# A change to a kernel

A Trainium2 kernel in Tile for eight cores. Each change is traced through the code before it is run; then its result is given, and at the end why.

## The inputs

From the reference program:

~~~python
kernel_name = 'mk_metaformer_d2_conv_nhwc128_02ee6d'
~~~

The reference program's inputs, by name, type and shape, before any split over the cores:

~~~text
x: bfloat16 [1, 256, 256, 128]
L0_conv_ln_scale: bfloat16 [128]
L0_conv_ln_bias: bfloat16 [128]
L0_conv_Wq: bfloat16 [128, 128]
L0_conv_Wk: bfloat16 [128, 128]
L0_conv_Wv: bfloat16 [128, 128]
L0_conv_Wb: bfloat16 [128, 4]
L0_conv_Wg: bfloat16 [128, 128]
L0_conv_Wo: bfloat16 [128, 128]
L0_ffn_W: bfloat16 [128, 128]
L0_ffn_V: bfloat16 [128, 128]
L0_ffn_gamma: bfloat16 [128]
L0_ffn_beta: bfloat16 [128]
L1_conv_ln_w: bfloat16 [128]
L1_conv_ln_b: bfloat16 [128]
L1_conv_W1: bfloat16 [256, 256]
L1_conv_b1: bfloat16 [256]
L1_conv_W2: bfloat16 [64, 64]
L1_conv_b2: bfloat16 [64]
L1_conv_W3: bfloat16 [4, 4]
L1_conv_b3: bfloat16 [4]
L1_conv_We: bfloat16 [128, 128]
L1_conv_be: bfloat16 [128]
L1_ffn_router_w: bfloat16 [128, 8]
L1_ffn_router_b: bfloat16 [8]
L1_ffn_expert_w: bfloat16 [8, 128, 128]
L1_ffn_expert_b: bfloat16 [8, 128]
~~~

## The kernel

This version passes the check below.

~~~python
from contextlib import ExitStack
from concourse import mybir
import concourse.bass as bass
from concourse.replica_groups import get_cc_xor_peer_info
import numpy as np
F32 = mybir.dt.float32
F16 = mybir.dt.float16
BF = mybir.dt.bfloat16
I32 = mybir.dt.int32
AF = mybir.ActivationFunctionType
OP = mybir.AluOpType
AX = mybir.AxisListType
GRP = [list(range(8))]
FTHR = 0.0
VMAX = 3900.0
CS = 15.8
KW = 8
CL = 16
NCH = 512
NCHS = 512
def input_shard_spec():
    return {"x": (None, ("core_a", "core_b", "hbm"), None, None)}
def _consts():
    g = np.arange(256)
    ah, aw = g // 16, g % 16
    r2 = np.zeros((64, 256), np.float32)
    r2[(ah // 2) * 8 + aw // 2, g] = 1
    k2 = (ah % 2) * 2 + aw % 2
    m2 = (k2[:, None] == k2[None, :]).astype(np.float32)
    r3 = np.zeros((4, 256), np.float32)
    r3[(ah // 8) * 2 + aw // 8, g] = 1
    k3 = (ah % 8) * 8 + aw % 8
    m3 = (k3[:, None] == k3[None, :]).astype(np.float32)
    sel = np.zeros((8, 16), np.float32)
    for r in range(8):
        if r > 0:
            sel[r, r - 1] = 1
            sel[r, 8] = 1
    return r2, m2, r3, m3, sel
class Ker:
    def __init__(self, tc, ins, outs, flag):
        self.tc, self.nc, self.ins, self.out, self.flag = tc, tc.nc, ins, outs[0], flag
        r2n, m2n, r3n, m3n, seln = _consts()
        it = self.nc.inline_tensor
        self.consts = [it(a, name=n) for a, n in ((r2n, "c_r2"), (m2n, "c_m2"), (r3n, "c_r3"), (m3n, "c_m3"), (seln, "c_sel"))]
    def rsqrt(self, pool, v, n, tag):
        nc = self.nc
        yi = pool.tile([128, n], I32, name=tag + "yi")
        nc.vector.tensor_scalar(out=yi[:], in0=v.bitcast(I32), scalar1=1, scalar2=None, op0=OP.logical_shift_right)
        nc.vector.tensor_scalar(out=yi[:], in0=yi[:], scalar1=-1, scalar2=0x5F3759DF, op0=OP.mult, op1=OP.add)
        y = yi[:].bitcast(F32)
        t = pool.tile([128, n], F32, name=tag + "t")
        r = pool.tile([128, n], F32, name=tag + "r")
        for it in range(2):
            nc.vector.tensor_tensor(out=t[:], in0=y, in1=y, op=OP.mult)
            nc.vector.tensor_tensor(out=t[:], in0=t[:], in1=v, op=OP.mult)
            nc.vector.tensor_scalar(out=t[:], in0=t[:], scalar1=-0.5, scalar2=1.5, op0=OP.mult, op1=OP.add)
            nc.vector.tensor_tensor(out=r[:], in0=t[:], in1=y, op=OP.mult)
            y = r[:]
        return r
    def ln_stats(self, pool, src, n, mul, eps, tag):
        nc = self.nc
        st = pool.tile([128, n, 6], F32, name=tag + "st")
        for t in range(n):
            nc.vector.bn_stats(out=st[:, t, :], in_=src[t])
        mean = pool.tile([128, n], F32, name=tag + "mean")
        var = pool.tile([128, n], F32, name=tag + "var")
        d = pool.tile([128, n], F32, name=tag + "d")
        nb = pool.tile([128, n], F32, name=tag + "nb")
        nc.gpsimd.tensor_tensor(out=mean[:], in0=st[:, :, 1], in1=st[:, :, 4], op=OP.add)
        nc.gpsimd.tensor_tensor(out=d[:], in0=st[:, :, 1], in1=st[:, :, 4], op=OP.subtract)
        nc.vector.tensor_tensor(out=var[:], in0=st[:, :, 2], in1=st[:, :, 5], op=OP.add)
        nc.gpsimd.tensor_tensor(out=d[:], in0=d[:], in1=d[:], op=OP.mult)
        nc.vector.tensor_scalar(out=var[:], in0=var[:], scalar1=mul / 128.0, scalar2=eps, op0=OP.mult, op1=OP.add)
        nc.vector.tensor_scalar(out=d[:], in0=d[:], scalar1=0.25 * mul, scalar2=None, op0=OP.mult)
        nc.vector.tensor_tensor(out=var[:], in0=var[:], in1=d[:], op=OP.add)
        nc.gpsimd.tensor_scalar(out=mean[:], in0=mean[:], scalar1=0.5, scalar2=None, op0=OP.mult)
        r = self.rsqrt(pool, var[:], n, tag)
        nc.vector.tensor_tensor(out=nb[:], in0=mean[:], in1=r[:], op=OP.mult)
        nc.vector.tensor_scalar(out=nb[:], in0=nb[:], scalar1=-1.0, scalar2=None, op0=OP.mult)
        return mean, r, nb
    def norm(self, eng, out, in_, mean, r, nb, t):
        nc = self.nc
        if eng in "vp":
            (nc.vector if eng == "v" else nc.gpsimd).tensor_scalar(out=out, in0=in_, scalar1=mean[:, t : t + 1], scalar2=r[:, t : t + 1], op0=OP.subtract, op1=OP.mult)
        else:
            nc.scalar.activation(out=out, in_=in_, func=AF.Identity, scale=r[:, t : t + 1], bias=nb[:, t : t + 1])
    def evac(self, k, out, in_):
        if k % 2 == 0:
            self.nc.vector.tensor_copy(out=out, in_=in_)
        else:
            self.nc.scalar.activation(out=out, in_=in_, func=AF.Copy)
    def run(self, safe):
        tc, nc, ins = self.tc, self.nc, self.ins
        mm = nc.tensor.matmul
        V, S, P = nc.vector, nc.scalar, nc.gpsimd
        d_r2, d_m2, d_r3, d_m3, d_sel = self.consts
        sfx = "_safe" if safe else ""
        pid = nc.sync.partition_id()
        with tc.sbuf_pool(name="cst" + sfx, bufs=1) as cp, tc.sbuf_pool(name="wk" + sfx, bufs=2) as wk, tc.sbuf_pool(name="big" + sfx, bufs=1) as bg:
            stk = ExitStack()
            pp = stk.enter_context(tc.psum_pool(name="ps" + sfx, bufs=2))
            psM = lambda dt=F32, n=512: pp.tile([128, n], dt, name="o", tag="o")
            psO = psM
            psT = lambda dt=F16, n=1024: pp.tile([128, n], dt, name="m", tag="m", bufs=1)
            psG = lambda: pp.tile([128, 512], F32, name="gr", tag="gram", bufs=1)
            psS = lambda: pp.tile([128, 1024], F32, name="s", tag="s")
            x = bg.tile([128, 32, 2, 128], BF, name="x", tag="X")
            xd = ins["x"][0].rearrange("i (p e) c -> p i e c", e=2)
            for g in range(4):
                nc.sync.dma_start(out=x[:, g * 8 : g * 8 + 8], in_=xd[:, g * 8 : g * 8 + 8])
            def load(nm, shape, view=None):
                t = cp.tile(shape, BF, name="ld_" + nm)
                nc.scalar.dma_start(out=t[:], in_=view if view is not None else ins[nm][:, :])
                return t
            def col(nm, n=128):
                t = cp.tile([n, 1], BF, name="ldc_" + nm)
                nc.scalar.dma_start(out=t[:], in_=ins[nm][:].rearrange("(c o) -> c o", o=1))
                f = cp.tile([n, 1], F32, name="ldf_" + nm)
                P.tensor_copy(out=f[:], in_=t[:])
                return t, f
            Wq, Wk, Wv, Wg, Wo = (load("L0_conv_" + n, [128, 128]) for n in ("Wq", "Wk", "Wv", "Wg", "Wo"))
            Wb = load("L0_conv_Wb", [128, 4])
            _, ls = col("L0_conv_ln_scale")
            lb, _ = col("L0_conv_ln_bias")
            Wf = load("L0_ffn_W", [128, 128])
            Vf = load("L0_ffn_V", [128, 128])
            _, gam = col("L0_ffn_gamma")
            _, bet = col("L0_ffn_beta")
            idf = cp.tile([128, 128], F32, name="idf")
            P.memset(idf[:], 1.0)
            P.affine_select(out=idf[:], in_=idf[:], pattern=[[-1, 128]], compare_op=OP.is_equal, fill=0.0, base=0, channel_multiplier=1)
            idh = cp.tile([128, 128], F16, name="idh")
            idb = cp.tile([128, 128], BF, name="idb")
            V.tensor_copy(out=idh[:], in_=idf[:])
            V.tensor_copy(out=idb[:], in_=idf[:])
            ones32 = cp.tile([128, 32], BF, name="ones32")
            P.memset(ones32[:], 2.0**-41)
            ncs = cp.tile([128, 1], F32, name="ncs")
            P.memset(ncs[:], -CS)
            oneh = cp.tile([128, 128], F16, name="oneh")
            P.memset(oneh[:], 1.0)
            onef = cp.tile([128, 1], F32, name="onef")
            P.memset(onef[:], 1.0)
            sc = 1.0 / 32**0.5
            wq, wk_, wg = (cp.tile([128, 128], F16, name="h" + n) for n in ("wq", "wk", "wg"))
            wvb = cp.tile([128, 132], F16, name="hwvb")
            wv, wb = wvb[:, 0:128], wvb[:, 128:132]
            V.tensor_scalar(out=wq[:], in0=Wq[:], scalar1=ls[:], scalar2=sc, op0=OP.mult, op1=OP.mult)
            for a, b_ in ((wk_[:], Wk), (wv, Wv), (wg[:], Wg), (wb, Wb)):
                V.tensor_scalar(out=a, in0=b_[:], scalar1=ls[:], scalar2=None, op0=OP.mult)
            wo = cp.tile([128, 128], BF, name="hwo")
            V.tensor_scalar(out=wo[:], in0=Wo[:], scalar1=2.0**-41, scalar2=None, op0=OP.mult)
            pq = psM()
            mm(pq[:, 0:1], lhsT=Wq[:], rhs=lb[:], start=True, stop=True)
            mm(pq[:, 1:2], lhsT=Wg[:], rhs=lb[:], start=True, stop=True)
            qb = cp.tile([128, 1], F32, name="qb")
            gb = cp.tile([128, 1], F32, name="gb")
            V.tensor_scalar(out=qb[:], in0=pq[:, 0:1], scalar1=sc, scalar2=None, op0=OP.mult)
            V.tensor_copy(out=gb[:], in_=pq[:, 1:2])
            mm(pq[:, 2:3], lhsT=Wv[:], rhs=lb[:], start=True, stop=True)
            vbc = cp.tile([128, 1], F32, name="vbc")
            V.tensor_copy(out=vbc[:], in_=pq[:, 2:3])
            wov = cp.tile([128, 128], F16, name="hwov")
            V.tensor_scalar(out=wov[:], in0=Wo[:], scalar1=vbc[:], scalar2=None, op0=OP.mult)
            znT = bg.tile([128, 64, 128], F16, name="znT", tag="A")
            qT = bg.tile([128, 32, 256], F16, name="qT", tag="B")
            kT = bg.tile([128, 32, 256], F16, name="kT", tag="C")
            tg = bg.tile([128, 32, 256], F16, name="tg", tag="E")
            vt = bg.tile([128, 64, 128], F16, name="vt", tag="D")
            bsend = bg.tile([128, 4, 2, 32], F16, name="bsend")
            for g in range(4):
                zn = wk.tile([128, 16, 128], F16, name="zn", tag="lnA")
                src = [x[:, g * 8 + t // 2, t % 2, :] for t in range(16)]
                mean, r, nb = self.ln_stats(wk, src, 16, 1 + 1e-5, 1e-11, "ln")
                for t in range(16):
                    self.norm("v" if t % 2 else "a", zn[:, t, :], src[t], mean, r, nb, t)
                for h in range(2):
                    pt = psM(F16, 1024)
                    for t in range(8):
                        nc.tensor.transpose(pt[:, t * 128 : t * 128 + 128], zn[:, h * 8 + t, :], idh[:])
                    t0 = g * 16 + h * 8
                    self.evac(h, znT[:, t0 : t0 + 8, :], pt[:].rearrange("p (t c) -> p t c", t=8))
                for h in range(4):
                    t0 = g * 16 + h * 4
                    pt = psS()
                    for t in range(4):
                        c0 = (t // 2) * 512 + (t % 2) * 132
                        mm(pt[:, c0 : c0 + 132], lhsT=znT[:, t0 + t, :], rhs=wvb[:], start=True, stop=True)
                    pt4 = pt[:].rearrange("p (a f) -> p a f", a=2)[:, :, 0:264].rearrange("p a (b c) -> p a b c", b=2)
                    self.evac(h, vt[:, t0 : t0 + 4, :].rearrange("p (a b) c -> p a b c", a=2), pt4[:, :, :, 0:128])
                    self.evac(h + 1, bsend[:].rearrange("p h e i -> p i e h")[:, t0 // 2 : t0 // 2 + 2], pt4[:, :, :, 128:132])
            brecv = wk.tile([128, 8, 256], F16, name="brecv", tag="srecv", bufs=1)
            with tc.collective(replica_groups=GRP, shared_outs=[brecv[:]], sems=1) as cc:
                inc = cc.remote_dma_broadcast_einops(brecv[:], bsend[:].rearrange("p h e i -> p (h e i)"), remote_sem=cc.sems[0], repeat="R p f -> S p R f")
                cc.wait_inc(cc.sems[0], inc, acquire=[brecv[:]])
            bT = bg.tile([128, 4, 2, 256], F16, name="bT", tag="bT")
            for h in range(4):
                for ej in range(2):
                    V.tensor_copy(
                        out=bT[:, h, :, ej * 128 : ej * 128 + 128].rearrange("p e (R m) -> p R e m", R=8),
                        in_=brecv[:].rearrange("p R (h e m f) -> p R h e m f", h=4, e=2, m=16)[:, :, h, :, :, ej],
                    )
            znf = znT[:].rearrange("p t c -> p (t c)")
            gsigs = []
            for n in range(16):
                c0 = slice(n * 512, n * 512 + 512)
                pt = psS()
                mm(pt[:, 0:512], lhsT=wq[:], rhs=znf[:, c0], start=True, stop=True)
                mm(pt[:, 512:1024], lhsT=wk_[:], rhs=znf[:, c0], start=True, stop=True)
                V.tensor_scalar(out=qT[:].rearrange("p i j -> p (i j)")[:, c0], in0=pt[:, 0:512], scalar1=qb[:], scalar2=None, op0=OP.add)
                self.evac(n, kT[:].rearrange("p i j -> p (i j)")[:, c0], pt[:, 512:1024])
                pg = psM()
                mm(pg[:], lhsT=wg[:], rhs=znf[:, c0], start=True, stop=True)
                gsig = S.activation(out=tg[:].rearrange("p i j -> p (i j)")[:, c0], in_=pg[:], func=AF.Sigmoid, bias=gb[:])
                gsigs.append(gsig)
            x1 = bg.tile([128, 64, 128], F16, name="x1", tag="F")
            xt = bg.tile([128, CL, NCH + 1], F16, name="xt", tag="G")
            gram = psG()
            nosync = mybir.DependencyInfo(mybir.DependencyClass.NoSync, mybir.DependencyReason.DATA)
            pl_ = S.preload_act_table_set("natural_log_exp_and_others")
            for sg in gsigs:
                tc.add_manual_dep(pl_.ins, sg.ins.name, nosync, reason="table order")
            pes, pos = {}, {}
            acc = cp.tile([128, 64], F32, name="acc")
            def scores(i, hp):
                ps = psS()
                for h2 in range(2):
                    mm(ps[:, h2 * 512 : h2 * 512 + 512], lhsT=idh[:], rhs=bT[:, hp * 2 + h2].rearrange("p e j -> p (e j)"), start=True, stop=True)
                for kt in range(2):
                    for h2 in range(2):
                        h = hp * 2 + h2
                        c0 = h2 * 512 + kt * 256
                        mm(ps[:, c0 : c0 + 256], lhsT=kT[32 * h : 32 * h + 32, i, kt * 128 : kt * 128 + 128], rhs=qT[32 * h : 32 * h + 32, i, :], start=False, stop=True, skip_group_check=True)
                pe = pes[i, hp] = wk.tile([128, 2, 2, 256], BF, name="pe", tag="pe", bufs=4)
                ex = S.activation(out=pe[:].rearrange("p a b c -> p (a b c)"), in_=ps[:], func=AF.Exp, bias=ncs[:], accum_out=acc[:, i * 2 + hp : i * 2 + hp + 1])
                tc.add_manual_dep(ex.ins, pl_.ins.name, nosync, reason="table order")
            def values(i):
                pe = [pes.pop((i, 0)), pes.pop((i, 1))]
                po = pos[i] = psO()
                for kt in range(2):
                    for h in range(4):
                        mm(po[32 * h : 32 * h + 32, 0:256], lhsT=vt[:, i * 2 + kt, 32 * h : 32 * h + 32], rhs=pe[h // 2][:, h % 2, kt, :], start=(kt == 0), stop=(kt == 1), skip_group_check=True)
                for kt in range(2):
                    for h in range(4):
                        mm(po[32 * h : 32 * h + 32, 256:512], lhsT=ones32[:], rhs=pe[h // 2][:, h % 2, kt, :], start=(kt == 0), stop=(kt == 1), skip_group_check=True)
            def finish_row(i):
                po = pos.pop(i)
                a = wk.tile([128, 256], F32, name="att")
                V.tensor_scalar(out=a[:], in0=po[:, 256:512], scalar1=2.0**63, scalar2=2.0**-63, op0=OP.min, op1=OP.max)
                S.activation(out=a[:], in_=a[:], func=AF.Ln)
                S.activation(out=a[:], in_=a[:], func=AF.Exp, scale=-1.0)
                V.tensor_tensor(out=a[:], in0=po[:, 0:256], in1=a[:], op=OP.mult)
                o = wk.tile([128, 256], BF, name="oT")
                P.tensor_tensor(out=o[:], in0=tg[:, i, :], in1=a[:], op=OP.mult)
                return po, o
            def project(i, po, o):
                for e in range(2):
                    ce = slice(e * 128, e * 128 + 128)
                    mm(po[:, ce], lhsT=tg[:, i, ce], rhs=wov[:], start=True, stop=False)
                    mm(po[:, ce], lhsT=o[:, ce], rhs=wo[:], start=False, stop=True)
                V.tensor_tensor(out=x1[:, i * 2 : i * 2 + 2, :], in0=po[:, 0:256].rearrange("p (e c) -> p e c", e=2), in1=x[:, i], op=OP.add)
            def ln2(i0):
                st = wk.tile([128, 8, 6], F32, name="l2st")
                for t in range(8):
                    V.bn_stats(out=st[:, t, :], in_=x1[:, i0 * 2 + t, :])
                mean, var, d = (wk.tile([128, 8], F32, name="l2" + n_) for n_ in ("mean", "var", "d"))
                P.tensor_tensor(out=mean[:], in0=st[:, :, 1], in1=st[:, :, 4], op=OP.add)
                P.tensor_tensor(out=d[:], in0=st[:, :, 1], in1=st[:, :, 4], op=OP.subtract)
                P.tensor_tensor(out=var[:], in0=st[:, :, 2], in1=st[:, :, 5], op=OP.add)
                P.tensor_tensor(out=d[:], in0=d[:], in1=d[:], op=OP.mult)
                P.tensor_scalar(out=mean[:], in0=mean[:], scalar1=0.5, scalar2=None, op0=OP.mult)
                P.tensor_scalar(out=d[:], in0=d[:], scalar1=32.0, scalar2=128.0 * 1e-5, op0=OP.mult, op1=OP.add)
                P.tensor_tensor(out=var[:], in0=var[:], in1=d[:], op=OP.add)
                S.activation(out=var[:], in_=var[:], func=AF.Ln, scale=1.0 / 128)
                S.activation(out=var[:], in_=var[:], func=AF.Exp, scale=-0.5)
                xn = wk.tile([128, 8, 129], F16, name="xn", tag="xn", bufs=2)
                P.memset(xn[:, :, 128:129], 1.0)
                for t in range(8):
                    eng = V if t % 2 else P
                    eng.tensor_scalar(out=xn[:, t, 0:128], in0=x1[:, i0 * 2 + t, :], scalar1=mean[:, t : t + 1], scalar2=var[:, t : t + 1], op0=OP.subtract, op1=OP.mult)
                return xn
            def tr2(i0, xn):
                pt = psT()
                for t in range(8):
                    tt = i0 * 2 + t
                    nc.tensor.transpose(pt[:, t * 128 : t * 128 + 128], xn[:, t, 0:128], idh[:])
                    mm(gram[:, 0:129], lhsT=xn[:, t, 0:128], rhs=xn[:, t, :], start=(tt == 0), stop=(tt == 63), skip_group_check=True)
                for k in range(4):
                    ii = i0 + k
                    V.tensor_copy(
                        out=xt[:, :, 1 + ii * 16 : 17 + ii * 16].rearrange("p (m e) q -> p e q m", e=2),
                        in_=pt[:, k * 256 : k * 256 + 256].rearrange("p (e q m) -> p e q m", e=2, q=16),
                    )
            wof = cp.tile([128, 128], F16, name="hwof") if safe else None
            if safe:
                V.tensor_copy(out=wof[:], in_=Wo[:])
            def safe_row(i):
                po = psO()
                for jt in range(2):
                    cj = slice(jt * 128, jt * 128 + 128)
                    for h in range(4):
                        ps = psS()
                        for kt in range(2):
                            mm(ps[:, kt * 128 : kt * 128 + 128], lhsT=bT[:, h, kt, cj], rhs=idh[:], start=True, stop=True)
                        mm(ps[:, 512:768], lhsT=qT[32 * h : 32 * h + 32, i, cj], rhs=kT[32 * h : 32 * h + 32, i, :], start=True, stop=True)
                        sb = wk.tile([128, 256], F32, name="att")
                        V.tensor_copy(out=sb[:], in_=ps[:, 0:256])
                        V.tensor_tensor(out=sb[:], in0=sb[:], in1=ps[:, 512:768], op=OP.add)
                        m = wk.tile([128, 1], F32, name="smax")
                        V.tensor_reduce(out=m[:], in_=sb[:], axis=AX.X, op=OP.max)
                        V.tensor_scalar(out=sb[:], in0=sb[:], scalar1=m[:], scalar2=None, op0=OP.subtract)
                        S.activation(out=sb[:], in_=sb[:], func=AF.Exp)
                        V.tensor_reduce(out=m[:], in_=sb[:], axis=AX.X, op=OP.add)
                        V.reciprocal(out=m[:], in_=m[:])
                        pn = wk.tile([128, 256], F16, name="oT")
                        V.tensor_scalar(out=pn[:], in0=sb[:], scalar1=m[:], scalar2=None, op0=OP.mult)
                        pt = psT()
                        for kt in range(2):
                            nc.tensor.transpose(pt[:, kt * 128 : kt * 128 + 128], pn[:, kt * 128 : kt * 128 + 128], idh[:])
                        pe = wk.tile([128, 2, 128], F16, name="pe", tag="pe", bufs=4)
                        V.tensor_copy(out=pe[:].rearrange("p a c -> p (a c)"), in_=pt[:, 0:256])
                        for kt in range(2):
                            mm(po[32 * h : 32 * h + 32, cj], lhsT=vt[:, i * 2 + kt, 32 * h : 32 * h + 32], rhs=pe[:, kt, :], start=(kt == 0), stop=(kt == 1), skip_group_check=True)
                o = wk.tile([128, 256], F16, name="oT")
                V.tensor_tensor(out=o[:], in0=po[:, 0:256], in1=tg[:, i, :], op=OP.mult)
                px = psO()
                for e in range(2):
                    ce = slice(e * 128, e * 128 + 128)
                    mm(px[:, ce], lhsT=tg[:, i, ce], rhs=wov[:], start=True, stop=False)
                    mm(px[:, ce], lhsT=o[:, ce], rhs=wof[:], start=False, stop=True)
                V.tensor_tensor(out=x1[:, i * 2 : i * 2 + 2, :], in0=px[:, 0:256].rearrange("p (e c) -> p e c", e=2), in1=x[:, i], op=OP.add)
            if safe:
                for i in range(32):
                    safe_row(i)
                    if i % 4 == 3:
                        tr2(i - 3, ln2(i - 3))
            fin, lns = {}, {}
            for u in range(0 if safe else 64 + 16):
                i, kt = u // 2, u % 2
                if i < 32:
                    scores(i, kt)
                if kt == 1 and 1 <= i < 33:
                    values(i - 1)
                if kt == 1 and 0 <= i - 1 < 32:
                    fin[i - 1] = finish_row(i - 1)
                if kt == 0 and 0 <= i - 3 < 32:
                    project(i - 3, *fin.pop(i - 3))
                    if (i - 3) % 4 == 3:
                        lns[i - 6] = ln2(i - 6)
                if kt == 1 and (i - 8) in lns:
                    tr2(i - 8, lns.pop(i - 8))
            assert not lns and not fin
            NS = 129 + KW // 2
            ssend = wk.tile([128, NS], F32, name="ssend", bufs=1)
            V.tensor_copy(out=ssend[:, 0:129], in_=gram[:, 0:129])
            V.tensor_copy(out=ssend[:, 129:NS].bitcast(F16), in_=xt[:, CL - KW : CL, NCH])
            srecv = wk.tile([128, 8, NS], F32, name="srecv", tag="srecv", bufs=1)
            with tc.collective(replica_groups=GRP, shared_outs=[srecv[:]], sems=1) as cc:
                inc = cc.remote_dma_broadcast_einops(srecv[:], ssend[:], remote_sem=cc.sems[0], repeat="R p f -> S p R f")
                cc.wait_inc(cc.sems[0], inc, acquire=[srecv[:]])
            sel = cp.tile([128, 16], F32, name="sel")
            nc.sync.dma_start(out=sel[:], in_=d_sel[bass.ds(pid, 1), :].broadcast_to([128, 16]))
            hm = wk.tile([128, KW, 8], F32, name="hm")
            V.tensor_tensor(out=hm[:], in0=srecv[:, :, 129:NS].bitcast(F16).rearrange("p r k -> p k r"), in1=sel[:, 0:8].rearrange("p (o r) -> p o r", o=1).broadcast_to([128, KW, 8]), op=OP.mult)
            with nc.allow_low_precision(reason="one-hot pick"):
                V.tensor_reduce(out=xt[:, CL - KW : CL, 0], in_=hm[:], axis=AX.X, op=OP.add)
            gs = wk.tile([128, 129], F32, name="gs", bufs=1)
            V.tensor_reduce(out=gs[:], in_=srecv[:, :, 0:129].rearrange("p r f -> p f r"), axis=AX.X, op=OP.add)
            V.tensor_scalar(out=gs[:], in0=gs[:], scalar1=1.0 / 65536, scalar2=None, op0=OP.mult)
            good = cp.tile([128, 2], F32, name="good")
            if not safe:
                fz = wk.tile([128, 129], F32, name="fz", bufs=1)
                V.tensor_scalar(out=fz[:], in0=gs[:], scalar1=0.0, scalar2=0.0, op0=OP.mult, op1=OP.is_equal)
                V.tensor_reduce(out=good[:, 0:1], in_=fz[:], axis=AX.X, op=OP.min)
            WfT = cp.tile([128, 128], F32, name="WfT")
            pw = psM(BF, 1024)
            nc.tensor.transpose(pw[:, 0:128], Wf[:], idb[:])
            nc.tensor.transpose(pw[:, 128:256], Vf[:], idb[:])
            V.tensor_copy(out=WfT[:], in_=pw[:, 0:128])
            VT = cp.tile([128, 128], BF, name="VT")
            V.tensor_copy(out=VT[:], in_=pw[:, 128:256])
            p1 = psM()
            mm(p1[:, 0:128], lhsT=gs[:, 0:128], rhs=WfT[:], start=True, stop=True)
            mm(p1[:, 128:129], lhsT=WfT[:], rhs=gs[:, 128:129], start=True, stop=True)
            pr = wk.tile([128, 128], F32, name="pr")
            V.tensor_tensor(out=pr[:], in0=p1[:, 0:128], in1=WfT[:], op=OP.mult)
            mw = wk.tile([128, 1], F32, name="mw")
            V.tensor_copy(out=mw[:], in_=p1[:, 128:129])
            p2 = psM()
            mm(p2[:, 0:1], lhsT=pr[:], rhs=onef[:], start=True, stop=True)
            vv = wk.tile([128, 1], F32, name="vv")
            V.tensor_tensor(out=vv[:], in0=mw[:], in1=mw[:], op=OP.mult)
            V.tensor_tensor(out=vv[:], in0=p2[:, 0:1], in1=vv[:], op=OP.subtract)
            V.tensor_scalar(out=vv[:], in0=vv[:], scalar1=0.0, scalar2=1e-5, op0=OP.max, op1=OP.add)
            ra = self.rsqrt(wk, vv[:], 1, "bn")
            av = wk.tile([128, 1], F32, name="av")
            V.tensor_tensor(out=av[:], in0=ra[:], in1=gam[:], op=OP.mult)
            bb = wk.tile([128, 1], F32, name="bb")
            V.tensor_tensor(out=bb[:], in0=av[:], in1=mw[:], op=OP.mult)
            V.tensor_tensor(out=bb[:], in0=bet[:], in1=bb[:], op=OP.subtract)
            ws = wk.tile([128, 128], F16, name="ws")
            V.tensor_scalar(out=ws[:], in0=Wf[:], scalar1=av[:], scalar2=None, op0=OP.mult)
            pw2 = psM(F16, 1024)
            nc.tensor.transpose(pw2[:, 0:128], ws[:], idh[:])
            wsT = wk.tile([128, 128], F16, name="wsT")
            V.tensor_copy(out=wsT[:], in_=pw2[:, 0:128])
            ys = bg.tile([128, NCH, CL], F16, name="ys", tag="A")
            if not safe:
                yw = [wk.tile([128, NCH], F16, name=f"yw{q}", bufs=1) for q in range(2)]
                V.memset(yw[0][:], 0.5)
                for t in range(-KW, CL):
                    for gr in range(2):
                        c0 = gr * 256
                        pz = psS()
                        off = 1 if t >= 0 else 0
                        mm(pz[:, 0:256], lhsT=wsT[:], rhs=xt[:, t % CL, off + c0 : off + c0 + 256], start=True, stop=False)
                        k = t + KW
                        prev = yw[k % 2][:, c0 : c0 + 256] if t <= 0 else ys[:, c0 : c0 + 256, t - 1]
                        mm(pz[:, 0:256], lhsT=VT[:], rhs=prev, start=False, stop=True)
                        dst = yw[(k + 1) % 2][:, c0 : c0 + 256] if t < 0 else ys[:, c0 : c0 + 256, t]
                        S.activation(out=dst, in_=pz[:, 0:256], func=AF.Sigmoid, bias=bb[:])
                        if t == -1 and gr == 0:
                            V.tensor_tensor(out=yw[(k + 1) % 2][:, 0:1], in0=yw[(k + 1) % 2][:, 0:1], in1=sel[:, 8:9], op=OP.mult)
            else:
                yb = wk.tile([128, CL], F16, name="yb", bufs=1)
                V.memset(yb[:], 0.0)
                for rnd in range(8):
                    with tc.For_i(0, NCHS, 1) as ci:
                        for t in range(CL):
                            pz = psS()
                            mm(pz[:, 0:1], lhsT=wsT[:], rhs=xt[:, t, bass.ds(ci + 1, 1)], start=True, stop=False)
                            mm(pz[:, 0:1], lhsT=VT[:], rhs=yb[:, (t - 1) % CL : (t - 1) % CL + 1], start=False, stop=True)
                            S.activation(out=yb[:, t : t + 1], in_=pz[:, 0:1], func=AF.Sigmoid, bias=bb[:])
                        V.tensor_copy(out=ys[:, bass.ds(ci, 1), :].rearrange("p o t -> p (o t)"), in_=yb[:])
                    if rnd < 7:
                        es = wk.tile([128, 1], F32, name="es", bufs=1)
                        er = wk.tile([128, 8], F32, name="er", bufs=1)
                        V.tensor_copy(out=es[:], in_=yb[:, CL - 1 : CL])
                        with tc.collective(replica_groups=GRP, shared_outs=[er[:]], sems=1) as cc:
                            inc = cc.remote_dma_broadcast_einops(er[:], es[:], remote_sem=cc.sems[0], repeat="R p f -> S p (R f)")
                            cc.wait_inc(cc.sems[0], inc, acquire=[er[:]])
                        ec = wk.tile([128, 8], F32, name="ec", bufs=1)
                        V.tensor_tensor(out=ec[:], in0=er[:], in1=sel[:, 0:8], op=OP.mult)
                        V.tensor_reduce(out=es[:], in_=ec[:], axis=AX.X, op=OP.add)
                        V.tensor_copy(out=yb[:, CL - 1 : CL], in_=es[:])
            stk.close()
            stk = ExitStack()
            pp = stk.enter_context(tc.psum_pool(name="pt" + sfx, bufs=2))
            psY = lambda: pp.tile([128, 512], F32, name="y", tag="y", bufs=4)
            x2 = bg.tile([128, 2, 8, 2, 256], F16, name="x2", tag="E")
            x2t = x2[:].rearrange("p a s b (e c) -> p (a s b e) c", e=2)
            for n in range(8):
                pt = psM(F16, 1024)
                for t in range(8):
                    tt = n * 8 + t
                    i, e = tt // 2, tt % 2
                    nc.tensor.transpose(pt[:, t * 128 : t * 128 + 128], ys[:, i * 16 : i * 16 + 16, :].rearrange("p q m -> p (q m)")[:, e : 256 : 2], idh[:])
                V.tensor_tensor(out=x2t[:, n * 8 : n * 8 + 8, :], in0=pt[:].rearrange("p (t c) -> p t c", t=8), in1=x1[:, n * 8 : n * 8 + 8, :], op=OP.add)
            land2 = nc.dram_tensor("land2" + sfx, [2, 8, 2, 128, 256], F16)
            xg = bg.tile([128, 2, 2, 16, 128], F16, name="xg", tag="A")
            with tc.collective(replica_groups=GRP, shared_outs=[land2[:, :, :, :, :]], sems=2) as cc:
                tot = [0, 0]
                for be in range(2):
                    for al in range(2):
                        tot[be] += cc.remote_dma_broadcast_einops(land2[be, :, al], x2[:, al, :, be, :], remote_sem=cc.sems[be], rearrange="R p S f -> S R p f")
                for be in range(2):
                    cc.wait_inc(cc.sems[be], tot[be], acquire=[land2[be]])
                    for gt in range(2):
                        nc.sync.dma_start(
                            out=xg[:, gt, be].rearrange("p w c -> p (w c)"),
                            in_=land2[be, gt * 4 : gt * 4 + 4].rearrange("r a p f -> (r a p f)").rearrange("(q f) -> q f", q=128),
                        )
            if not safe:
                kb = wk.tile([128, 32], F32, name="kb", bufs=1)
                V.tensor_reduce(out=kb[:], in_=kT[:], axis=AX.X, op=OP.add)
                kblk = wk.tile([128, 4, 288], F16, name="kblk", bufs=1)
                P.memset(kblk[:], 0.0)
                for h in range(4):
                    hs = slice(32 * h, 32 * h + 32)
                    V.tensor_scalar(out=kblk[hs].rearrange("p a (b s) -> p a b s", s=36)[:, :, :, h], in0=kb[hs].rearrange("p (a b) -> p a b", a=4), scalar1=1.0 / 256, scalar2=None, op0=OP.mult)
                bi = wk.tile([128, 4, 128], F16, name="bi", bufs=1)
                P.memset(bi[:], 0.0)
                for h in range(4):
                    P.memset(bi[:, h].rearrange("p (q f) -> p q f", f=4)[:, :, h], 1.0 / 256)
                pj = psG()
                for h in range(4):
                    for kt in range(2):
                        mm(pj[:, 0:256], lhsT=bi[:, h, :], rhs=bT[:, h, kt, :], start=(h + kt == 0), stop=True, skip_group_check=True)
                for a in range(4):
                    for b in range(8):
                        mm(pj[32 * a : 32 * a + 32, 0:256], lhsT=kblk[:, a, b * 32 : b * 32 + 32], rhs=qT[:, a * 8 + b, :], start=False, stop=True, skip_group_check=True)
                ms = wk.tile([128, 2], F32, name="ms", bufs=1)
                mr = wk.tile([128, 16], F32, name="mr", bufs=1)
                V.tensor_reduce(out=ms[:, 0:1], in_=pj[:, 0:256], axis=AX.X, op=OP.min)
                V.tensor_reduce(out=ms[:, 1:2], in_=acc[:], axis=AX.X, op=OP.max)
                V.tensor_scalar(out=ms[:, 0:1], in0=ms[:, 0:1], scalar1=CS - 20.7, scalar2=None, op0=OP.is_ge)
                V.tensor_scalar(out=ms[:, 1:2], in0=ms[:, 1:2], scalar1=2.0**96, scalar2=None, op0=OP.is_le)
                with tc.collective(replica_groups=GRP, shared_outs=[mr[:]], sems=1) as cc:
                    inc = cc.remote_dma_broadcast_einops(mr[:], ms[:], remote_sem=cc.sems[0], repeat="R p f -> S p (R f)")
                    cc.wait_inc(cc.sems[0], inc, acquire=[mr[:]])
                V.tensor_reduce(out=ms[:, 0:1], in_=mr[:], axis=AX.X, op=OP.min)
                V.tensor_tensor(out=good[:, 0:1], in0=good[:, 0:1], in1=ms[:, 0:1], op=OP.mult)
                gv = None
                for k in range(5):
                    pv = psM()
                    mm(pv[:, 0:128], lhsT=(Vf if k == 0 else gv)[:], rhs=(Vf if k == 0 else gv)[:], start=True, stop=True)
                    gv = wk.tile([128, 128], F32, name="gv")
                    V.tensor_copy(out=gv[:], in_=pv[:, 0:128])
                gq = wk.tile([128, 128], F32, name="pr")
                V.tensor_tensor(out=gq[:], in0=gv[:], in1=gv[:], op=OP.mult)
                V.tensor_reduce(out=good[:, 1:2], in_=gq[:], axis=AX.X, op=OP.add)
                pf_ = psM()
                mm(pf_[0:1, 0:2], lhsT=onef[:], rhs=good[:], start=True, stop=True)
                g2 = wk.tile([1, 2], F32, name="g2", bufs=1)
                V.tensor_scalar(out=g2[:, 0:1], in0=pf_[0:1, 0:1], scalar1=127.5, scalar2=None, op0=OP.is_ge)
                V.tensor_scalar(out=g2[:, 1:2], in0=pf_[0:1, 1:2], scalar1=VMAX, scalar2=None, op0=OP.is_le)
                V.tensor_tensor(out=g2[:, 0:1], in0=g2[:, 0:1], in1=g2[:, 1:2], op=OP.mult)
                V.tensor_scalar(out=self.flag[:], in0=g2[:, 0:1], scalar1=0.5, scalar2=FTHR, op0=OP.is_lt, op1=OP.add)
            W1 = [load("L1_conv_W1", [128, 256], None if False else ins["L1_conv_W1"][k * 128 : k * 128 + 128, :]) for k in range(1)]
            W1b = cp.tile([128, 256], BF, name="ld_W1b")
            nc.scalar.dma_start(out=W1b[:], in_=ins["L1_conv_W1"][128:256, :])
            W1 = [W1[0], W1b]
            W2 = load("L1_conv_W2", [64, 64])
            W3 = load("L1_conv_W3", [4, 4])
            We = load("L1_conv_We", [128, 128])
            b1 = cp.tile([128, 2], BF, name="ld_b1")
            nc.scalar.dma_start(out=b1[:], in_=ins["L1_conv_b1"][:].rearrange("(t p) -> p t", p=128), allow_slow_non_contiguous=True)
            b2, _ = col("L1_conv_b2", 64)
            b3, _ = col("L1_conv_b3", 4)
            R2 = cp.tile([64, 256], BF, name="R2")
            P.dma_start(out=R2[:], in_=d_r2[:, :])
            R3 = cp.tile([4, 256], BF, name="R3")
            P.dma_start(out=R3[:], in_=d_r3[:, :])
            mk2 = cp.tile([128, 2, 256], BF, name="mk2")
            P.dma_start(out=mk2[:], in_=d_m2[:, :].rearrange("(t p) g -> p t g", p=128))
            mk3 = cp.tile([128, 2, 256], BF, name="mk3")
            P.dma_start(out=mk3[:], in_=d_m3[:, :].rearrange("(t p) g -> p t g", p=128))
            pa = psM(BF, 1024)
            nc.tensor.transpose(pa[0:64, 0:64], W2[:], idb[0:64, 0:64])
            nc.tensor.transpose(pa[:, 128:256], We[:], idb[:])
            W2T = cp.tile([64, 64], BF, name="W2T")
            V.tensor_copy(out=W2T[:], in_=pa[0:64, 0:64])
            WeT = cp.tile([128, 128], F16, name="WeT")
            V.tensor_copy(out=WeT[:], in_=pa[:, 128:256])
            pu = psM()
            mm(pu[0:64, 0:256], lhsT=W2T[:], rhs=R2[:], start=True, stop=True)
            U2 = cp.tile([64, 256], BF, name="U2")
            V.tensor_copy(out=U2[:], in_=pu[0:64, 0:256])
            pu3 = psM()
            mm(pu3[0:4, 0:256], lhsT=W3[:], rhs=R3[:], start=True, stop=True)
            U3 = cp.tile([4, 256], BF, name="U3")
            V.tensor_copy(out=U3[:], in_=pu3[0:4, 0:256])
            M2 = cp.tile([128, 2, 256], BF, name="M2")
            M3T = cp.tile([128, 2, 256], BF, name="M3T")
            for (R, U, mk, dst) in ((R2, U2, mk2, M2), (R3, U3, mk3, M3T)):
                for t in range(2):
                    pm = psM()
                    mm(pm[:, 0:256], lhsT=R[:, t * 128 : t * 128 + 128], rhs=U[:], start=True, stop=True)
                    V.tensor_tensor(out=dst[:, t, :], in0=pm[:, 0:256], in1=mk[:, t, :], op=OP.mult)
            AT = cp.tile([128, 2, 256], F16, name="AT")
            MT = cp.tile([128, 2, 256], F16, name="MT")
            for (L, Rr, dst) in ((None, M3T, AT), (W1, AT, MT)):
                for t in range(2):
                    pm = psM()
                    for q in range(2):
                        lh = M2[:, q, t * 128 : t * 128 + 128] if L is None else L[q][:, t * 128 : t * 128 + 128]
                        mm(pm[:, 0:256], lhsT=lh, rhs=Rr[:, q, :], start=(q == 0), stop=(q == 1))
                    V.tensor_copy(out=dst[:, t, :], in_=pm[:, 0:256])
            b2e = cp.tile([128, 2], BF, name="b2e")
            pm = psM()
            for t in range(2):
                mm(pm[:, t : t + 1], lhsT=R2[:, t * 128 : t * 128 + 128], rhs=b2[:], start=True, stop=True)
            V.tensor_copy(out=b2e[:], in_=pm[:, 0:2])
            pbc = psM()
            for q in range(2):
                mm(pbc[0:1, 0:256], lhsT=b1[:, q : q + 1], rhs=AT[:, q, :], start=(q == 0), stop=False)
            for q in range(2):
                mm(pbc[0:1, 0:256], lhsT=b2e[:, q : q + 1], rhs=M3T[:, q, :], start=False, stop=False)
            mm(pbc[0:1, 0:256], lhsT=b3[:], rhs=R3[:], start=False, stop=True)
            bc = cp.tile([1, 256], F16, name="bc")
            V.tensor_copy(out=bc[:], in_=pbc[0:1, 0:256])
            pse = psM()
            mm(pse[0:1, 0:128], lhsT=oneh[:, 0:1], rhs=WeT[:], start=True, stop=True)
            sWe = cp.tile([1, 128], F16, name="sWe")
            V.tensor_copy(out=sWe[:], in_=pse[0:1, 0:128])
            beR = cp.tile([33, 128], BF, name="beR")
            cbL = cp.tile([128, 2, 128], F16, name="cbL")
            cbR = cp.tile([128, 2, 128], F16, name="cbR")
            P.memset(cbL[:], 0.0)
            P.memset(cbR[:], 0.0)
            P.memset(cbL[32:33], 1.0)
            P.tensor_copy(out=cbL[0:1].rearrange("p t c -> p (t c)"), in_=bc[:])
            nc.scalar.dma_start(out=beR[32:33, :], in_=ins["L1_conv_be"][:].rearrange("(o c) -> o c", o=1))
            for t in range(2):
                P.tensor_copy(out=cbR[0:1, t, :], in_=sWe[:])
                P.tensor_copy(out=cbR[32:33, t, :], in_=beR[32:33, :])
            def rowb(nm, n=128):
                t = cp.tile([128, n], BF, name="rb_" + nm)
                nc.scalar.dma_start(out=t[:], in_=ins[nm][:].rearrange("(o c) -> o c", o=1).broadcast_to([128, n]))
                return t
            lw = rowb("L1_conv_ln_w")
            lbb = rowb("L1_conv_ln_b")
            u = bg.tile([128, 2, 2, 16, 128], F16, name="u", tag="D")
            x3 = bg.tile([128, 2, 2, 16, 128], F16, name="x3", tag="E")
            def ln3(b, hf):
                w0 = hf * 8
                src = [xg[:, t // 8, b, w0 + t % 8, :] for t in range(16)]
                mean, r, nb = self.ln_stats(wk, src, 16, 1 + 1e-5, 1e-11, "ln")
                h = wk.tile([128, 16, 128], F16, name="h3", tag="lnA")
                for t in range(16):
                    self.norm("v" if t % 2 else ("a" if t % 4 else "p"), h[:, t, :], src[t], mean, r, nb, t)
                V.tensor_tensor(out=h[:], in0=h[:], in1=lw[:].rearrange("p (o c) -> p o c", o=1).broadcast_to([128, 16, 128]), op=OP.mult)
                for g in range(2):
                    P.tensor_tensor(out=h[:, g * 8 : g * 8 + 8], in0=h[:, g * 8 : g * 8 + 8], in1=lbb[:].rearrange("p (o c) -> p o c", o=1).broadcast_to([128, 8, 128]), op=OP.add)
                    S.activation(out=u[:, g, b, w0 : w0 + 8, :], in_=h[:, g * 8 : g * 8 + 8], func=AF.Gelu)
            def mix(b, hf):
                for w2 in range(hf * 4, hf * 4 + 4):
                    pm = psY()
                    for k in range(2):
                        for gt in range(2):
                            mm(pm[:, k * 256 : k * 256 + 256], lhsT=u[:, gt, b, w2 * 2 + k, :], rhs=MT[:, gt, :], start=(gt == 0), stop=(gt == 1))
                    mT = wk.tile([128, 2, 2, 128], F16, name="mT")
                    self.evac(1, mT[:].rearrange("p a b c -> p (a b c)"), pm[:, 0:512])
                    pc = psM()
                    for kt in range(2):
                        mm(pc[:, kt * 256 : kt * 256 + 256], lhsT=cbL[:, kt, :], rhs=cbR[:].rearrange("p t c -> p (t c)"), start=True, stop=True)
                        for k in range(2):
                            c0 = (kt * 2 + k) * 128
                            mm(pc[:, c0 : c0 + 128], lhsT=mT[:, k, kt, :], rhs=WeT[:], start=False, stop=True, skip_group_check=True)
                    V.tensor_tensor(out=x3[:, :, b, w2 * 2 : w2 * 2 + 2, :], in0=pc[:].rearrange("p (a k c) -> p a k c", a=2, k=2), in1=xg[:, :, b, w2 * 2 : w2 * 2 + 2, :], op=OP.add)
            Ew = cp.tile([128, 8, 128], BF, name="Ew")
            nc.scalar.dma_start(out=Ew[:], in_=ins["L1_ffn_expert_w"][:, :, :].rearrange("e d c -> d e c"))
            Eb = cp.tile([128, 128], BF, name="Ebp")
            P.memset(Eb[:], 0.0)
            nc.scalar.dma_start(out=Eb[0:8, :], in_=ins["L1_ffn_expert_b"][:, :])
            gTs = [bg.tile([128, 16, 128], F16, name="gT0", tag="bT"), wk.tile([128, 16, 128], F16, name="gT1", tag="srecv", bufs=1)]
            for q in range(2):
                P.memset(gTs[q][:], 0.0)
            Rw = load("L1_ffn_router_w", [128, 8])
            rb = rowb("L1_ffn_router_b", 8)
            rbt = cp.tile([128, 8], F32, name="rbt")
            P.iota(rbt[:].bitcast(I32), pattern=[[1, 8]], base=0, channel_multiplier=0)
            rbi = cp.tile([128, 8], F32, name="rbi")
            V.tensor_scalar(out=rbi[:], in0=rbt[:].bitcast(I32), scalar1=-1e-6, scalar2=None, op0=OP.mult)
            V.tensor_tensor(out=rbi[:], in0=rbi[:], in1=rb[:], op=OP.add)
            ot = bg.tile([128, 2, 2, 16, 128], BF, name="ot", tag="X")
            ov = self.out[0].rearrange("(k a s b) (aw u f) c -> k b a aw s u (f c)", k=2, a=8, s=8, aw=16, u=2)
            def route(b, hf):
                w0 = hf * 8
                src = [x3[:, t // 8, b, w0 + t % 8, :] for t in range(16)]
                mean, r, nb = self.ln_stats(wk, src, 16, 1.0, 1e-5, "ln")
                xn4 = wk.tile([128, 16, 128], F16, name="xn4", tag="lnA")
                xnT = wk.tile([128, 16, 128], F16, name="xnT")
                for t in range(16):
                    self.norm("v" if t % 2 else "a", xn4[:, t, :], src[t], mean, r, nb, t)
                for q in range(2):
                    pt = psM(F16, 1024)
                    for t in range(8):
                        nc.tensor.transpose(pt[:, t * 128 : t * 128 + 128], xn4[:, q * 8 + t, :], idh[:])
                    self.evac(q, xnT[:, q * 8 : q * 8 + 8, :], pt[:].rearrange("p (t c) -> p t c", t=8))
                pl = psM()
                for t in range(16):
                    mm(pl[:, t * 8 : t * 8 + 8], lhsT=xnT[:, t, :], rhs=Rw[:], start=True, stop=True)
                L = wk.tile([128, 16, 8], F32, name="L")
                D = wk.tile([128, 16, 8], F32, name="D")
                m1 = wk.tile([128, 16], F32, name="m1")
                g1 = wk.tile([128, 16], F32, name="g1")
                bc8 = lambda a_: a_[:].rearrange("p (t o) -> p t o", o=1).broadcast_to([128, 16, 8])
                V.tensor_tensor(out=L[:], in0=pl[:, 0:128].rearrange("p (t e) -> p t e", e=8), in1=rbi[:].rearrange("p (o e) -> p o e", o=1).broadcast_to([128, 16, 8]), op=OP.add)
                V.tensor_reduce(out=m1[:], in_=L[:], axis=AX.X, op=OP.max)
                V.tensor_tensor(out=D[:], in0=L[:], in1=bc8(m1), op=OP.subtract)
                V.tensor_scalar(out=L[:], in0=D[:], scalar1=0.0, scalar2=-1e30, op0=OP.is_ge, op1=OP.mult)
                V.tensor_tensor(out=L[:], in0=L[:], in1=D[:], op=OP.add)
                V.tensor_reduce(out=m1[:], in_=L[:], axis=AX.X, op=OP.max)
                S.activation(out=g1[:], in_=m1[:], func=AF.Tanh, scale=-0.5)
                V.tensor_tensor(out=L[:], in0=L[:], in1=bc8(m1), op=OP.is_ge)
                V.tensor_scalar(out=m1[:], in0=g1[:], scalar1=-0.5, scalar2=0.5, op0=OP.mult, op1=OP.add)
                V.tensor_scalar(out=g1[:], in0=g1[:], scalar1=0.5, scalar2=0.5, op0=OP.mult, op1=OP.add)
                gt_ = wk.tile([128, 16, 8], F32, name="gates")
                V.scalar_tensor_tensor(out=gt_[:], in0=D[:], scalar=0.0, in1=bc8(g1), op0=OP.is_ge, op1=OP.mult)
                V.tensor_tensor(out=L[:], in0=L[:], in1=bc8(m1), op=OP.mult)
                V.tensor_tensor(out=gt_[:], in0=gt_[:], in1=L[:], op=OP.add)
                gh = wk.tile([128, 16, 8], F16, name="gh")
                V.tensor_copy(out=gh[:], in_=gt_[:])
                gT = gTs[hf]
                for q in range(2):
                    pg = psM(F16, 1024)
                    for t in range(8):
                        nc.tensor.transpose(pg[0:8, t * 128 : t * 128 + 128], gh[:, q * 8 + t, :], idh[:])
                    self.evac(q, gT[0:8, q * 8 : q * 8 + 8, :], pg[0:8, :].rearrange("p (t c) -> p t c", t=8))
                return xnT, gt_, gh, gT
            def experts(t4s, b, hf, xnT, gt_, gh, gT):
                w0 = hf * 8
                for t4 in t4s:
                    pf = psT(F32, 512) if t4 % 2 == 0 else psG()
                    for t1 in range(4):
                        t = t4 * 4 + t1
                        yg = wk.tile([128, 8, 128], F16, name="yg", tag="pe", bufs=4)
                        py = [psY(), psY()]
                        for hh in (1, 0):
                            mm(py[hh][:], lhsT=xnT[:, t, :], rhs=Ew[:, hh * 4 : hh * 4 + 4, :].rearrange("p e c -> p (e c)"), start=True, stop=True)
                        bcg = lambda g_, e0, e1: g_[:, t, e0:e1].rearrange("p (e o) -> p e o", o=1).broadcast_to([128, e1 - e0, 128])
                        S.activation(out=yg[:, 6:8, :].rearrange("p e c -> p (e c)"), in_=py[1][:, 256:512], func=AF.Copy)
                        P.tensor_tensor(out=yg[:, 6:8, :], in0=yg[:, 6:8, :], in1=bcg(gh, 6, 8), op=OP.mult)
                        for e in range(4, 6):
                            S.activation(out=yg[:, e, :], in_=py[1][:, (e - 4) * 128 : (e - 3) * 128], func=AF.Copy, scale=gt_[:, t, e : e + 1])
                        V.tensor_tensor(out=yg[:, 0:4, :], in0=py[0][:].rearrange("p (e c) -> p e c", e=4), in1=bcg(gt_, 0, 4), op=OP.mult)
                        fo = pf[:, t1 * 128 : t1 * 128 + 128]
                        for e in range(8):
                            mm(fo, lhsT=idh[:], rhs=yg[:, e, :], start=(e == 0), stop=False)
                        mm(fo, lhsT=gT[:, t, :], rhs=Eb[:], start=False, stop=True)
                    kt = t4 // 2
                    wq_ = w0 + (t4 % 2) * 4
                    V.tensor_tensor(out=ot[:, kt, b, wq_ : wq_ + 4, :], in0=pf[:].rearrange("p (t c) -> p t c", t=4), in1=x3[:, kt, b, wq_ : wq_ + 4, :], op=OP.add)
            def send(st, pieces):
                rvs, srcs = [], []
                for b, hf, kt in pieces:
                    rvs.append(bg.tile([128, 8, 1024], BF, name="rv", tag="CBFGADCB"[(b * 2 + hf) * 2 + kt]))
                    srcs.append(ot[:, kt, b, hf * 8 : hf * 8 + 8].rearrange("p w c -> p (w c)"))
                with tc.collective(replica_groups=GRP, shared_outs=[r_[:] for r_ in rvs], sems=len(rvs), stream=f"g{st}") as cc:
                    for arm in tc.SwitchCoreId([mybir.EngineType.Pool, mybir.EngineType.SP], n=128):
                        me = arm.logical % 8
                        if me:
                            to = get_cc_xor_peer_info(arm.logical, me)
                            for rv, src, sem in zip(rvs, srcs, cc.sems):
                                cc.remote_dma(rv[:, me, :], src, remote_sem=sem, pid=to.peer_pid, routing_id=to.peer_routing_id, dma_engine_mask=to.peer_dma_mask)
                        else:
                            cc.wait_entry_barrier(synchronizes=[r_[:] for r_ in rvs])
                            inc = sum(get_cc_xor_peer_info(arm.logical + r, r).peer_dma_mask.bit_count() for r in range(1, 8))
                            for rv, src in zip(rvs, srcs):
                                nc.sync.dma_start(out=rv[:, 0, :], in_=src)
                            for (b, hf, kt), rv, sem in zip(pieces, rvs, cc.sems):
                                cc.wait_inc(sem, inc, acquire=[rv[:]])
                                for a8 in range(8):
                                    nc.sync.dma_start(out=ov[kt, b, a8, :, :, hf], in_=rv[a8 * 16 : a8 * 16 + 16])
            ph = [(b, hf) for b in range(2) for hf in range(2)]
            rt = {}
            both = lambda g: [(*ph[g], 0), (*ph[g], 1)]
            sends = [both(0), both(1), both(2), both(3)[:1], both(3)[1:]]
            for step in ("l0", "l1", "m0", "r0", "l2", "m1", "r1", "e00", "e01", "e02", "e03", "l3", "m2", "r2", "e10", "e11", "s0", "e12", "e13", "m3", "r3", "e20", "e21", "s1", "e22", "e23", "e30", "s2", "e31", "e32", "s3", "e33", "s4"):
                g = int(step[1])
                if step[0] == "l":
                    ln3(*ph[g])
                elif step[0] == "m":
                    mix(*ph[g])
                elif step[0] == "r":
                    rt[g] = route(*ph[g])
                elif step[0] == "s":
                    send(g, sends[g])
                else:
                    experts([int(step[2])], *ph[g], *rt[g])
            stk.close()
def kernel(tc, ins, outs):
    nc = tc.nc
    with tc.sbuf_pool(name="flg", bufs=1) as fp:
        flag = fp.tile([1, 1], I32, name="flag")
        k = Ker(tc, ins, outs, flag)
        k.run(False)
        bad = nc.values_load(flag[0:1, 0:1], min_val=0, max_val=1)
        with tc.If(bad > 0):
            k.run(True)
~~~

## The check

Each version is built for the chip and then run in the instruction-level simulator with its race detector on. The run must end, and the outputs must be finite and agree with the reference within bounds. A version can fail by a data race, a semaphore race, a deadlock, NaN or inf, wrong values, a read of memory that it has not written, or a refusal by the build. The simulator fills memory that was never written with NaN and refuses most reads of bytes that still belong to an earlier tile. Tile gives a tile its slot at its first write; tiles of one tag take their slots in the order in which the code first writes them, while other ready work may be reordered; a deadlock over slots is found when the kernel is built.

## Change 1, to the kernel above

~~~diff
--- before.py
+++ after.py
@@ -719,7 +719,9 @@
                     rvs.append(bg.tile([128, 8, 1024], BF, name="rv", tag="CBFGADCB"[(b * 2 + hf) * 2 + kt]))
                     srcs.append(ot[:, kt, b, hf * 8 : hf * 8 + 8].rearrange("p w c -> p (w c)"))
                 with tc.collective(replica_groups=GRP, shared_outs=[r_[:] for r_ in rvs], sems=len(rvs), stream=f"g{st}") as cc:
-                    for arm in tc.SwitchCoreId([mybir.EngineType.Pool, mybir.EngineType.SP], n=128):
+                    for rv, src in zip(rvs, srcs):
+                        nc.sync.dma_start(out=rv[:, 0, :], in_=src)
+                    for arm in tc.SwitchCoreId([mybir.EngineType.Pool], n=128):
                         me = arm.logical % 8
                         if me:
                             to = get_cc_xor_peer_info(arm.logical, me)
@@ -728,12 +730,11 @@
                         else:
                             cc.wait_entry_barrier(synchronizes=[r_[:] for r_ in rvs])
                             inc = sum(get_cc_xor_peer_info(arm.logical + r, r).peer_dma_mask.bit_count() for r in range(1, 8))
-                            for rv, src in zip(rvs, srcs):
-                                nc.sync.dma_start(out=rv[:, 0, :], in_=src)
-                            for (b, hf, kt), rv, sem in zip(pieces, rvs, cc.sems):
+                            for rv, sem in zip(rvs, cc.sems):
                                 cc.wait_inc(sem, inc, acquire=[rv[:]])
-                                for a8 in range(8):
-                                    nc.sync.dma_start(out=ov[kt, b, a8, :, :, hf], in_=rv[a8 * 16 : a8 * 16 + 16])
+                for (b, hf, kt), rv in zip(pieces, rvs):
+                    for a8 in range(8):
+                        nc.sync.dma_start(out=ov[kt, b, a8, :, :, hf], in_=rv[a8 * 16 : a8 * 16 + 16])
             ph = [(b, hf) for b in range(2) for hf in range(2)]
             rt = {}
             both = lambda g: [(*ph[g], 0), (*ph[g], 1)]
~~~

### Trace

1. The diff, hunk by hunk, all inside `send`.
 - Hunk 1 puts `nc.sync.dma_start(out=rv[:, 0, :], in_=src)` ahead of the switch, outside every arm. It touches block 0 of each `rv`, tags `"CBFGADCB"`.
 - Hunk 1 also shortens the switch's engine list from `[Pool, SP]` to `[Pool]`.
 - Hunk 2 removes the local copy from the `else` arm. The `wait_inc` loop over `cc.sems` stays there.
 - Hunk 2 moves the eight output DMAs per piece, which read `rv[a8 * 16 : a8 * 16 + 16]` into `ov`, out of the arm and past the end of the collective. They now run with no condition on the core.

2. Which core runs which arm? The switch is `tc.SwitchCoreId(..., n=128)` and each arm takes `me = arm.logical % 8`. For a group whose first core is logical 0, core 0 has me = 0 and takes `else`, and cores 1 to 7 take `if me`. On core 3, `get_cc_xor_peer_info(arm.logical, me)` pairs 3 with xor 3, which gives core 0. On core 7 it is 7 xor 7, again core 0. The count agrees: `inc` sums over r = 1..7 the mask of sender `arm.logical + r` with xor r, that is, seven senders aiming at the me = 0 core. This is a gather into core 0, not an all-to-all exchange.

3. The local copy. `rv` is `[128, 8, 1024]` BF, so each partition holds 8 × 1024 × 2 = 16384 bytes, and block 0 is bytes 0 to 2047. Could the earlier copy collide with a peer's write? A peer with me = 1 writes `rv[:, 1, :]`, bytes 2048 to 4095; me = 7 writes bytes 14336 to 16383. No remote block overlaps block 0. The source is this piece's `ot[:, kt, b, hf * 8 : hf * 8 + 8]`, written by `experts` before the step `s`; SP reads it as a traced access, so Tile orders it after the adds. Both sides are SBUF with 128 partitions of equal dtype, legal for a DMA on the SP queue. The copy now also runs on cores 1 to 7, into their own `rv`; by itself this gives them defined bytes in block 0 only.

4. Slot reuse for that copy. The first `rv` of `sends[0]` uses tag C, held before by `kT`; the second uses B, held by `qT`. In the fast path the last readers of those are the `kb` reduction and the `pj` matmuls, long before `s0`. Tag C returns in `sends[3]` (index (1*2+1)*2+0 = 6), where the previous holder is the `rv` of send 0, and its readers are the output DMAs. These are now traced outside the switch, so the release of the slot waits on them. `sends[4]` takes tag B at index 7 in the same way. No order is lost there.

5. The semaphore wait on core 0. `cc.wait_inc(sem, inc, acquire=[rv[:]])` remains in the me = 0 arm, one semaphore per piece, with `inc` unchanged. The arm now runs on Pool alone, while the output DMA sits on SP. Is there anything between them? The acquire names `rv[:]`, so a later traced read of `rv` on SP depends on the Pool instruction, and Tile generates cross-engine waits. The Trainium skill says a DMA that reads another DMA's bytes needs the completion semaphore, and on core 0 the chain through Pool carries it: full count, then Pool, then SP. Core 0's block 0 is covered by the DMA dependency of the hoisted copy. On core 0 all eight blocks are therefore written before `rv` is read out.

6. Could the Pool wait hang? Pool on core 0 holds at `s0` until seven peers have sent. The peers' sends need their own `ot` and the entry barrier; they need nothing that core 0's Pool does after `s0`. The earlier switch also included Pool, so Pool was already occupied by this switch. No cycle shows.

7. The output DMAs on cores 1 to 7. In the old code the lines
 `nc.sync.dma_start(out=ov[kt, b, a8, :, :, hf], in_=rv[a8 * 16 : a8 * 16 + 16])`
 stood in the `else` arm, so only core 0 ran them. Now the loop `for (b, hf, kt), rv in zip(pieces, rvs)` runs on every core. Take core 3, send 0, a8 = 0: it reads partitions 0 to 15, all 8 blocks, 16384 bytes each. Who writes those bytes on core 3? Block 0 comes from its own local copy. For blocks 1 to 7 the only writer is `cc.remote_dma(rv[:, me, :], ...)`, whose destination is always `to`, core 0 by step 2. No core sends to core 3. Blocks 1 to 7 on core 3, bytes 2048 to 16383 of each partition, have no writer under the name `rv`.

8. What do those bytes hold? In send 0 the slot is tag C, last filled by `kT`, a `[128, 32, 256]` F16 tile of exactly 16384 bytes, so the bytes are old `kT` contents that still belong to that earlier tile. A middle trip, a8 = 4, reads partitions 64 to 79 with the same seven blocks unwritten; the last, a8 = 7, reads 112 to 127 likewise. Does any wait or acquire close it? The `acquire=[rv[:]]` is traced only in the me = 0 arms, so the build may see `rv` as fully written, but on core 3 that arm does not run and nothing lands. The read meets bytes of an earlier tile.

9. Side effect at the destination: `ov` is a view of the whole output on each core, so cores 1 to 7 also put wrong blocks into their output. Whether the outputs of the eight cores share memory is not in the printed lines; the read of the source comes before any such write.

10. Weighing. The hoisted copy, the slots, the semaphore count and the Pool-to-SP order all close. The unconditioned output read does not: on seven of eight cores, on every schedule, the first `ov` DMA of `sends[0]` reads seven blocks of `rv` that nobody wrote and that last belonged to `kT`. A race or wrong values in `ov` would come only after that read. The forecast is a refused read of another tile's bytes.

Verdict before the run: it reads memory that it has not written, or goes out of bounds (chance of passing: 4 in 100).

### Result

The version read memory that it had not written, or went out of bounds.

~~~text
concourse.bass_interp.WorkerFailure: Worker process crashed during simulation: 2 (exit code 1), 3 (exit code 1), 4 (exit code 1), 5 (exit code 1), 6 (exit code 1), 7 (exit code 1), 8 (exit code 1)
Worker 2 raised RuntimeError: Attempt to read data for sbuf tensor rv_4611 (id: 452) accessed memory that's potentially conflicting with
- kT_189 (line 168, id: 42)
(The other workers' errors are in this exception's `raised`, and on stderr.)
~~~

## Why change 1 failed

Another version passed the same check. Against the failing version:

~~~diff
--- before.py
+++ after.py
@@ -732,9 +732,11 @@
                             inc = sum(get_cc_xor_peer_info(arm.logical + r, r).peer_dma_mask.bit_count() for r in range(1, 8))
                             for rv, sem in zip(rvs, cc.sems):
                                 cc.wait_inc(sem, inc, acquire=[rv[:]])
-                for (b, hf, kt), rv in zip(pieces, rvs):
-                    for a8 in range(8):
-                        nc.sync.dma_start(out=ov[kt, b, a8, :, :, hf], in_=rv[a8 * 16 : a8 * 16 + 16])
+                for arm in tc.SwitchCoreId([mybir.EngineType.SP], n=128):
+                    if arm.logical % 8 == 0:
+                        for (b, hf, kt), rv in zip(pieces, rvs):
+                            for a8 in range(8):
+                                nc.sync.dma_start(out=ov[kt, b, a8, :, :, hf], in_=rv[a8 * 16 : a8 * 16 + 16])
             ph = [(b, hf) for b in range(2) for hf in range(2)]
             rt = {}
             both = lambda g: [(*ph[g], 0), (*ph[g], 1)]
~~~

The output loop `for (b, hf, kt), rv in zip(pieces, rvs)` left the `else` arm, so every core runs it. `cc.remote_dma(rv[:, me, :], ...)` only targets the core with `me` 0, and the hoisted `nc.sync.dma_start(out=rv[:, 0, :], in_=src)` fills block 0 alone. On the seven other cores blocks 1 to 7 (bytes 2048 to 16383 of each partition) have no writer. In send 0 the tag-C `rv` sits in the slot of `kT`, also 16384 bytes, so the first read of it meets `kT` bytes, as the message says. Seven workers, 2 to 8, failed, which fits cores 1 to 7.

The deciding rule comes from the message: most reads of bytes still belonging to an earlier tile are refused, this DMA's among them. The wait cannot help: `cc.wait_inc` only declares a count, and a dependent after the join waits for the largest over the arms, padded on the others; padding writes no data.

The repair's `SwitchCoreId([mybir.EngineType.SP], n=128)` with `if arm.logical % 8 == 0` restricts the reads to the core that received every block. That cures the fault. On a chip the other cores would copy stale `kT` bytes to their `ov`; whether that harms the result depends on whether the eight outputs share memory, which is not printed (not run).

The trace in hindsight. The forecast was right, by the right cause: steps 7 and 8 decided it, finding no writer for blocks 1 to 7 and `kT` as the old tenant. Two steps are false about the wait. Step 5: "full count, then Pool, then SP"; `cc.wait_inc` executes nothing, and the SP read itself waits for the count through `acquire=`. Step 6: "Pool on core 0 holds at `s0` until seven peers have sent"; `cc.wait_inc` itself holds no engine there. Step 8's remark that the build "may see `rv` as fully written" was a guess. The recounted bytes, blocks and tag indices hold. Step 9's second fault, stale blocks sent to `ov`, is absent from the passing version; whether outputs share memory stays open.

To carry over. When DMAs move out of a per-core arm, list for each core who writes the bytes they read; a wait padded at the join orders the read but does not fill the buffer on cores that receive nothing.
